# A change to a kernel

A Trainium2 kernel in raw Bass. Each change is traced through the code before it is run; then its result is given, and at the end why.

## The inputs

From the reference program:

~~~python
kernel_name = 'mk_gnn_resnorm_d1_gnn_r8_4a25e2'
_drawn_inputs = setup_inputs
def setup_inputs(seed: int=0):
    np.random.seed(seed)
    _w = jnp.asarray
    def _rec_inputs():
        import jax
        import jax.numpy as jnp
        _gk = jax.random.key(seed)
        x = -0.0005121 + 1.001 * jax.random.normal(jax.random.fold_in(_gk, 1), (12500, 64), jnp.float32)
        src = jax.random.randint(jax.random.fold_in(_gk, 2), (400000,), 0, 12500, jnp.int32)
        dst = jnp.minimum((12500 * jax.random.uniform(jax.random.fold_in(_gk, 3), (400000,)) ** 2.0).astype(jnp.int32), 99999)
        _o = jnp.argsort(dst, stable=True)
        src = src[_o]
        dst = dst[_o]
        edge_attr_64 = -8.16379e-05 + 0.999858 * jax.random.normal(jax.random.fold_in(_gk, 12), (400000, 64), jnp.float32)
        return (x, src, dst, edge_attr_64)
    x, src, dst, edge_attr_64 = _rec_inputs()
    def _L0_gnn_setup():
        import jax, jax.numpy as jnp
        import numpy as np
        N_NODES = 6250
        N_EDGES = 200000
        HID = 64
        key = jax.random.key(seed)
        ks = jax.random.split(key, 8)
        node_feat = jax.random.normal(ks[0], (N_NODES, HID), dtype=jnp.float32)
        edge_feat = jax.random.normal(ks[1], (N_EDGES, HID), dtype=jnp.float32)
        src = jax.random.randint(ks[2], (N_EDGES,), 0, N_NODES, dtype=jnp.int32)
        dst = jax.random.randint(ks[3], (N_EDGES,), 0, N_NODES, dtype=jnp.int32)
        s1 = 1.0 / np.sqrt(HID)
        s2 = 1.0 / np.sqrt(2 * HID)
        W1 = jax.random.uniform(ks[4], (HID, 2 * HID), jnp.float32, -s1, s1)
        b1 = jax.random.uniform(ks[5], (2 * HID,), jnp.float32, -s1, s1)
        W2 = jax.random.uniform(ks[6], (2 * HID, HID), jnp.float32, -s2, s2)
        b2 = jax.random.uniform(ks[7], (HID,), jnp.float32, -s2, s2)
        return {'node_feat': node_feat, 'edge_feat': edge_feat, 'src': src, 'dst': dst, 'W1': W1, 'b1': b1, 'W2': W2, 'b2': b2}
    _L0_gnn_all = _L0_gnn_setup()
    _L0_gnn_in = {k: v for k, v in _L0_gnn_all.items() if k in ('W1', 'b1', 'W2', 'b2')}
    del _L0_gnn_all
    return {'x': x, 'src': src, 'dst': dst, 'edge_attr_64': edge_attr_64, 'L0_gnn_W1': _L0_gnn_in['W1'], 'L0_gnn_b1': _L0_gnn_in['b1'], 'L0_gnn_W2': _L0_gnn_in['W2'], 'L0_gnn_b2': _L0_gnn_in['b2']}
def setup_inputs(seed=0):
    import zlib
    import numpy as np
    out = dict(_drawn_inputs(seed))
    spreads = {}
    factors = {'L0_gnn_b1': 3.143}
    for name, (base, spread) in spreads.items():
        noise = np.random.default_rng([zlib.crc32(name.encode()), seed]).standard_normal(out[name].shape)
        drawn = base * np.exp(spread * noise) if base else spread * noise
        out[name] = jnp.asarray(drawn.astype(out[name].dtype))
    for name, factor in factors.items():
        out[name] = (out[name] * factor).astype(out[name].dtype)
    return out
~~~

## The kernel

This version passes the check below. Parts that the changes do not touch are left out, as marked.

~~~python
import math
import numpy as np
from collections import namedtuple
from contextlib import ExitStack
import concourse.bass as bass
from concourse import mybir
P = 128
LN_EPS = 1e-5
PARTS = 3
TOP = 256
CROWS = 86
FINE = 16
RARE = 1e-7
Unit = namedtuple("Unit", "first width nodes block row passes")
Slot = namedtuple("Slot", "group col n width key_cols pieces")
Piece = namedtuple("Piece", "unit at cols opens closes")
def rare_above(mean, cap):
    if mean >= cap:
        return False
    term, total, k = math.exp(-mean + (cap + 1) * math.log(mean) - math.lgamma(cap + 2)), 0.0, cap + 1
    while term > 1e-30:
        total, k = total + term, k + 1
        term *= mean / k
    return total <= RARE
def plan(n_nodes, n_edges, counted, hi):
    before = lambda n: n_edges * math.sqrt(min(n, n_nodes) / n_nodes)
    spread = lambda e: math.sqrt(e * (1 - e / n_edges))
    end = 1
    while before(end) - 5.5 * spread(before(end)) < counted:
        end += 1
    def runs(n, w):
        d, t = before(n + w) - before(n), 1
        while not rare_above(d, P * t - (FINE - 1)):
            t += 1
        return t
    units, windows, n, block, row = [], [], 0, 0, 0
    while n < end:
        best = None
        for w, nodes in ((1, 5), (2, 4), (3, 3), (4, 4)):
# ... lines 40 to 43 left out
        _, w, nodes, ts = best
        if row + nodes > P:
            block, row = block + 1, 0
        units.append(Unit(n, w, nodes, block, row, tuple(ts)))
        n, row = n + nodes, row + nodes
    passes = []
# ... lines 50 to 55 left out
    while at < len(passes):
        width, n = passes[at][2], 1
        while (at + n < len(passes) and (at + n) % P and passes[at + n][2] == width and n < 10
               and (n + 1) * width * hi <= 10 * hi):
            n += 1
        pieces = []
        for k in range(n):
            u, col, _, first, last = passes[at + k]
            if not pieces or pieces[-1].unit != u:
                pieces.append(Piece(u, k, [], first, False))
            pieces[-1].cols.append(col)
            pieces[-1] = pieces[-1]._replace(closes=last)
        slots.append(Slot(at // P, at % P, n, width, width * hi, pieces))
        at += n
    groups = -(-at // P)
    ranges = []
    for g in range(groups):
        low, high = windows[g * P][0], windows[min(at, g * P + P) - 1][0]
        a = math.floor((before(low) - 5.5 * spread(before(low))) / FINE) - 1
        b = math.ceil((before(high) + 5.5 * spread(before(high))) / FINE) + 1
        ranges.append((max(0, a), min(counted // FINE, b)))
    return units, slots, windows, ranges
def narrow_chunks(n_nodes, n_edges, chunk, wide, most):
    before = lambda n: n_edges * math.sqrt(min(n, n_nodes) / n_nodes)
    count = 0
    while count < most:
        at = chunk * (count + 1)
        node = math.ceil(n_nodes * ((at + 5.5 * math.sqrt(at * (1 - at / n_edges))) / n_edges) ** 2)
        mean = before(node + wide) - before(node + 1)
        tail = mean - chunk
        if tail <= 0 or math.exp(-tail * tail / (2 * mean)) > RARE:
            break
        count += 1
    return count
def within(value, top):
    return value if isinstance(value, int) else value.with_bounds(min_val=0, max_val=top)
def timeline(units, slots, groups, gathered, counted):
    cost = [x.n * (195 + 92 * x.width) + 500 for x in slots]
    S, total = len(slots), sum(cost)
    FIRST, LAST = 90.0, 36.0 + 7.2 * gathered + 1.4 * groups
    begin, run = [], 0
    for c in cost:
        begin.append(FIRST + (LAST - FIRST) * run / total)
        run += c
    chunk = (LAST - 36.0) / gathered
    gathers_at = [[] for _ in range(S + 1)]
    s = 0
    for g in range(5 * gathered):
        while s < S and begin[s] < 36.0 + chunk * g / 5:
            s += 1
        gathers_at[s].append(divmod(g, 5))
    jobs = [(36.0 + chunk * (k + 1.4) + 6.0, "gather", k) for k in range(gathered)]
    jobs += [(70.0 + (LAST - 70.0) * (i + .5) / counted, "count", i) for i in range(counted)]
    jobs.sort()
    jobs_at = [[] for _ in range(S + 1)]
    s = 0
    for place, (t, kind, i) in enumerate(jobs):
        while s < S and begin[s] < t:
            s += 1
        jobs_at[s].append((place, kind, i))
    return gathers_at, jobs_at
def build(nc, x, src, dst, edge_attr, w1, b1, w2, b2, out):
    f32, i32, i16, bf16 = mybir.dt.float32, mybir.dt.int32, mybir.dt.int16, mybir.dt.bfloat16
    f16 = mybir.dt.float16
    ALU, ACT, AX = mybir.AluOpType, mybir.ActivationFunctionType, mybir.AxisListType
    N, D = x.shape
    E = src.shape[0]
    HID = w1.shape[1]
    TILES = 5
    CHUNK = P * TILES
    NCH = E // CHUNK
    ROWS = NCH // TILES
    ROW = TILES * CHUNK
    RT = TILES * TILES
    CCH = CROWS * TILES
    GCH = NCH - CCH
    COUNTED = CCH * CHUNK
    assert NCH * CHUNK == E and ROWS * TILES == NCH and ROWS <= P
    SHIFT = 6
    WIN = 1 << SHIFT
    NWIN = -(-N // WIN)
    SLIM = WIN // 2
    NARROW_ROWS = narrow_chunks(N, E, CHUNK, SLIM, CCH) // TILES
    width_of = lambda kind, i: SLIM if kind == "count" and i < NARROW_ROWS * TILES else WIN
    HI = -(-N // P)
    LOG_P = P.bit_length() - 1
    FH = 8
    FN = FH * P
    FB = N // FN
    FREST = HI - FB * FH
    LAST = N - (HI - 1) * P
    AGG = max(HI * P, N + WIN)
    assert FB % 2 == 0 and FREST == 2 and FREST * P <= 512
    FINES = ROW // FINE
    CFINE = CROWS * FINES
    UNITS, SLOTS, WINDOWS, RANGES = plan(N, E, COUNTED, HI)
    NU, NS, GROUPS = len(UNITS), len(SLOTS), len(RANGES)
    BLOCKS = UNITS[-1].block + 1
    assert UNITS[-1].first + UNITS[-1].nodes <= N and BLOCKS >= 4 and GROUPS <= P
    SPAN = max(b - a for a, b in RANGES)
    REC = 3 * FINE
    RUN = P // FINE
    PAD = max(0, max(RANGES[r // P][1] + RUN * j + RUN for r, (_, _, j) in enumerate(WINDOWS)) - CFINE)
    assert PAD <= 5 * P
    DENSE = [u for u, x in enumerate(UNITS) if max(x.passes) * P > TOP]
    LIST = GROUPS * P
    BLOCK_UNITS = [[u for u, x in enumerate(UNITS) if x.block == b] for b in range(BLOCKS)]
    BLOCK_ROWS = [sum(UNITS[u].nodes for u in us) for us in BLOCK_UNITS]
    BLOCK_NODE = [UNITS[us[0]].first for us in BLOCK_UNITS]
    UNIT_END = {p.unit: s for s, x in enumerate(SLOTS) for p in x.pieces if p.closes}
    BLOCK_END = [UNIT_END[us[-1]] for us in BLOCK_UNITS]
    PIECES = [(s, k) for s, x in enumerate(SLOTS) for k in range(len(x.pieces))]
    SLOT_PIECES = [sum(len(x.pieces) for x in SLOTS[:s + 1]) for s in range(NS)]
    UNIT_PIECES = {SLOTS[s].pieces[k].unit: n + 1 for n, (s, k) in enumerate(PIECES)}
    BANKS = 3
    GROUP_FIRST = [next(s for s, x in enumerate(SLOTS) if x.group == g) for g in range(GROUPS)]
    GROUP_LAST = [max(s for s, x in enumerate(SLOTS) if x.group == g) for g in range(GROUPS)]
    GATHERS_AT, JOBS_AT = timeline(UNITS, SLOTS, GROUPS, GCH, CCH)
    PLACE = {(kind, i): place for jobs in JOBS_AT for place, kind, i in jobs}
    at_slots = lambda pairs: {s: [g for t, g in pairs if t == s] for s in {t for t, _ in pairs}}
    EARLY_GROUPS = 2
    later = range(EARLY_GROUPS, GROUPS)
    SEARCH_LOAD = at_slots([(max(0, GROUP_FIRST[g] - 18), g) for g in later])
    SEARCH = at_slots([(max(0, GROUP_FIRST[g] - 11), g) for g in later])
    SUBTRACT = at_slots([(max(0, GROUP_FIRST[g] - 5), g) for g in later])
    TURN_TABLE = at_slots([(max(0, GROUP_FIRST[g] - 6), g) for g in later])
    MULTIPLY, TURN_SUMS, ADD_SUMS = {}, {}, {}
    for b in range(BLOCKS):
        s0, s1 = BLOCK_END[b] + 2, (BLOCK_END[b + 1] - 1 if b + 1 < BLOCKS else NS)
        s0, n = min(s0, NS), max(1, s1 - s0)
        for k in range(n):
            MULTIPLY.setdefault(min(s0 + k, NS), []).append((b, HI * k // n, HI * (k + 1) // n))
        TURN_SUMS.setdefault(min(s0 + n + 1, NS), []).append(b)
        ADD_SUMS.setdefault(min(s0 + n + 3, NS), []).append(b)
    XC = PARTS * D + 1
    LAG = 2
    AT_REGS = 16
    OSLOTS = 4
    RING = 3
    TABLES = 3
    GSLOTS, XSLOTS, CSLOTS = 10, 3, 6
    edge_v = edge_attr.rearrange("(c p j) f -> c p (j f)", p=P, j=TILES)
    src_v = src.rearrange("(t e) -> t e", t=ROWS)
    dst_v = dst.rearrange("(t e) -> t e", t=ROWS)
    x_v = x[0:(HI - 1) * P, :].rearrange("(h p) f -> p h f", p=P)
    src_c = src.rearrange("(c p j) -> c p j", p=P, j=TILES)
    out_v = out[0:(HI - 1) * P, :].rearrange("(h p) f -> p h f", p=P)
    record_dram = nc.dram_tensor("edge_records", (CFINE + PAD, REC), i16, kind="Internal").ap()
    most_dram = nc.dram_tensor("fine_most", (CFINE,), i16, kind="Internal").ap()
    chunk_dram = nc.dram_tensor("chunk_rows", (2, NCH), i32, kind="Internal").ap()
    with ExitStack() as ctx:
        def sb(name, shape, dt=f32):
            return ctx.enter_context(nc.sbuf_tensor(name, shape, dt))
        def sem(name):
            return ctx.enter_context(nc.semaphore(name))
        ident = sb("ident", [P, P])
        ident_h = sb("ident_h", [P, P], f16)
        iota_row = sb("iota_row", [P, WIN])
        iota_key = sb("iota_key", [P, 4 * HI], f16)
        iota_lo = sb("iota_lo", [P, P], f16)
# ... lines 216 to 221 left out
        degrees = sb("degrees", [P, BLOCKS])
        over = sb("over", [P, len(DENSE) + TILES])
        rel_t = sb("rel_t", [P, NCH * TILES], i16)
        idx_t = sb("idx_t", [P, GCH * TILES], i32)
        idx_redo = sb("idx_redo", [P, TILES], i32)
# ... lines 227 to 272 left out
        XH = HI // 2
# ... lines 274 to 285 left out
        counted_ps = ctx.enter_context(nc.psum_tensor("counted_ps", [P, 2048], f32))
# ... lines 287 to 291 left out
        chunk_ps = [ctx.enter_context(nc.psum_tensor(f"chunk_ps{k}", [P, 512], f32)) for k in range(2)]
        sums_ps = ctx.enter_context(nc.psum_tensor("sums_ps", [P, 512], f32))
        turn_ps = ctx.enter_context(nc.psum_tensor("turn_ps", [P, 512], f32))
# ... lines 295 to 319 left out
        gathered = [sem(f"gathered{s}") for s in range(XSLOTS)]
        mixed = sem("mixed")
        marked, summed, added = sem("marked"), sem("summed"), sem("added")
# ... lines 323 to 334 left out
        TURNED = {"idx": (in_chunk(src_f), [count_ps[0][:, 0:512], count_ps[0][:, 512:1024]], 4),
                  "rel": (in_chunk(rel), [count_ps[1][:, 0:512], count_ps[1][:, 512:1024]], 4)}
        def turns(name):
            _, banks, per = TURNED[name]
            for g, k in enumerate(range(0, RT, per)):
                n = min(per, RT - k)
                yield k, n, banks[g % 2][:, 0:n * ROWS].rearrange("p (k t) -> p k t", k=n)
        NTURNS = {name: len(list(turns(name))) for name in TURNED}
        ADDED = {}
# ... lines 344 to 352 left out
        ALL_ADDED = len(ADDED)
        assert ALL_ADDED == NCH + BLOCKS
        LISTS = 0
# ... lines 356 to 365 left out
        NLISTS = 2 * len(runs_of) + 2
        CONSTS = 9
        @block.sync
        def _(sp):
            sp.dma_start(src_i, src_v).then_inc(src_in, 16)
            sp.dma_start(dst_i, dst_v).then_inc(dst_in, 16)
            def load_gathered(k):
                s = k % GSLOTS
                sp.dma_start(gmsg[:, s * TILES * D:(s + 1) * TILES * D], edge_v[CCH + k]).then_inc(gin[s], 16)
            def load_counted(i):
                s = i % CSLOTS
                sp.dma_start(cmsg[:, s * TILES * D:(s + 1) * TILES * D], edge_v[i]).then_inc(cin[s], 16)
            def load_most(g):
                a, b = RANGES[g]
                if g >= 2:
                    sp.wait_ge(searched, g - 1)
                sp.dma_start(most_b[g % 2][:, 0:b - a],
                             most_dram[a:b].rearrange("(o n) -> o n", o=1).broadcast_to([P, b - a])).then_inc(most_in[g % 2], 16)
# ... lines 384 to 399 left out
            sp.wait_ge(most_made, 1)
            sp.dma_start(most_dram.rearrange("(t k) -> t k", t=CROWS), most[0:CROWS, :]).then_inc(most_out, 16)
            sp.wait_ge(records_made, 2)
            sp.dma_start(record_dram[0:CFINE, :].rearrange("(t b) k -> t (b k)", t=CROWS),
                         counts[0][0:CROWS, 0:FINES * REC].bitcast(i16)).then_inc(records_out, 16)
            sp.wait_ge(most_out, 16)
            for g in range(EARLY_GROUPS):
# ... lines 407 to 409 left out
            sp.wait_ge(x_pad, 1)
            sp.dma_start(x_all[0:LAST, (HI - 1) * D:], x[(HI - 1) * P:, :]).then_inc(x_in, 16)
            sp.wait_ge(chunk_made, 2)
            sp.dma_start(chunk_dram.rearrange("k (t s) -> t k s", t=ROWS), chunk_out[:, :, :]).then_inc(chunk_out_done, 16)
# ... lines 414 to 417 left out
            for s in range(NS + 1):
                for g in SEARCH_LOAD.get(s, []):
                    load_most(g)
                for place, kind, i in JOBS_AT[s]:
                    after = i + (GSLOTS if kind == "gather" else CSLOTS)
                    if after < (GCH if kind == "gather" else CCH):
                        sp.wait_ge(summed, place + 1)
                        if kind == "gather":
                            load_gathered(after)
# ... lines 427 to 436 left out
            def load_x(b, k):
                sp.dma_start(x_res[k], x_v[:, bass.ds(within(b * FH, (FB - 1) * FH), FH), :]).then_inc(x_res_in[k], 16)
# ... lines 439 to 441 left out
            def store(b, k):
                sp.wait_ge(out_ready, b + 1)
                sp.dma_start(out_v[:, bass.ds(within(b * FH, (FB - 1) * FH), FH), :], outb[k]).then_inc(stored[k], 16)
# ... lines 445 to 450 left out
            sp.dma_start(x_res[0][:, 0, :], x_v[:, HI - 2, :]).then_inc(x_res_in[0], 16)
            sp.dma_start(x_res[0][0:LAST, 1, :], x[(HI - 1) * P:, :]).then_inc(x_res_in[0], 16)
            store(FB - 2, 0)
            store(FB - 1, 1)
            sp.wait_ge(out_ready, FB + 1)
            sp.dma_start(out_v[:, HI - 2, :], outb[0][:, 0, :]).then_inc(stored[0], 16)
            sp.dma_start(out[(HI - 1) * P:, :], outb[0][0:LAST, 1, :]).then_inc(stored[0], 16)
            sp.wait_ge(stored[0], 16 * (FB // 2 + 2))
            sp.wait_ge(stored[1], 16 * (FB // 2))
        @block.gpsimd
        def _(pool):
# ... lines 462 to 464 left out
            nc.gpsimd.affine_select(out=ident[:, :], in_=ident[:, :], compare_op=ALU.not_equal, fill=1.0, base=0,
                                    pattern=[[-1, P]], channel_multiplier=1).then_inc(idents_made, 1)
            def iota(to, pattern, base, done):
                nc.gpsimd.iota(to, pattern=pattern, base=base, channel_multiplier=0,
                               allow_small_or_imprecise_dtypes=True).then_inc(done, 1)
# ... lines 470 to 487 left out
            nc.gpsimd.memset(degrees[:, :], 0.0).then_inc(degrees_zeroed, 1)
            nc.gpsimd.memset(over[:, len(DENSE):], 0.0).then_inc(over_zeroed, 1)
            pool.wait_ge(lists_moved, 32)
            nc.gpsimd.memset(x_all[:, (HI - 1) * D:], 0.0).then_inc(x_pad, 1)
            def gather(k, j):
                t = k % XSLOTS
                if k >= XSLOTS and j == 0:
                    pool.wait_ge(mixed, k - XSLOTS + 1)
                at, of = t * TILES + j, k * TILES + j
                pool.indirect_dma_start(xmsg[:, at * D:(at + 1) * D], None, x,
                                        bass.IndirectOffsetOnAxis(ap=idx_t[:, of:of + 1], axis=0)
                                        ).then_inc(gathered[t], 16)
            def mix(k):
                s, t = k % GSLOTS, k % XSLOTS
                pool.wait_ge(gin[s], 16 * (k // GSLOTS + 1))
                pool.wait_ge(gathered[t], 16 * TILES * (k // XSLOTS + 1))
                to = gmsg[:, s * TILES * D:(s + 1) * TILES * D]
                nc.gpsimd.tensor_tensor(to, to, xmsg[:, t * TILES * D:(t + 1) * TILES * D], ALU.add).then_inc(mixed, 1)
            def load_records(g):
                pool.wait_ge(run_ready, g + 1)
                pool.wait_ge(records_out, 32)
                if g >= 2:
                    pool.wait_ge(tables_turned, g - 1)
                pool.indirect_dma_start(records[g % 2][:, :], None, record_dram,
                                        bass.IndirectOffsetOnAxis(ap=run_at[g % 2][:, 0:1], axis=0)
                                        ).then_inc(records_in[g % 2], 16)
# ... lines 514 to 527 left out
            with pool.If(0 < redo):
                nc.gpsimd.iota(win_start, pattern=[[WIN, NWIN]], base=0, channel_multiplier=0,
                               allow_small_or_imprecise_dtypes=True).then_inc(redo_iota, 1)
                with pool.Fori(32, 32 * NCH + 1, 32) as due:
                    pool.wait_ge(consts_made, CONSTS)
                    pool.wait_ge(redo_in, due)
                    for j in range(TILES):
                        pool.indirect_dma_start(gmsg[:, j * D:(j + 1) * D], None, x,
                                                bass.IndirectOffsetOnAxis(ap=idx_redo[:, j:j + 1], axis=0),
                                                compute_op=ALU.add).then_inc(redo_gathered, 16)
            def normalize(b, k, n=FH, first=False):
                pool.wait_ge(rstd_ready, b + 1)
                if not first:
                    pool.wait_ge(stored[k], b * 8 - 8 * k)
                nc.gpsimd.tensor_tensor(outb[k][:, 0:n, :], cen[k][:, 0:n, :],
                                        rstd[k][:, 0:n].unsqueeze(2).broadcast_to([P, n, D]),
                                        ALU.mult).then_inc(out_ready, 1)
# ... lines 545 to 551 left out
        def _(act):
            act.wait_ge(src_in, 16)
            nc.scalar.copy(src_f, src_i).then_inc(src_copied, 1)
            def part(h, k):
                if k == 0:
                    act.wait_ge(x_in, 32)
                else:
                    act.wait_ge(rest[h], k)
                nc.scalar.copy(x_part(h, k),
                               x_half[h].rearrange("p (h f) -> p h f", h=XH)).then_inc(parted[h][k], 1)
            for g, (k, n, ps) in enumerate(turns("idx")):
                act.wait_ge(turned["idx"], g + 1)
                nc.scalar.copy(idx_t[:, :].rearrange("p (t k) -> p k t", k=RT)[:, k:k + n, :],
                               ps[:, :, CROWS:ROWS]).then_inc(taken["idx"], 1)
            act.wait_ge(taken["rel"], NTURNS["rel"])
            act.wait_ge(records_made, 2)
            act.wait_ge(consts_made, CONSTS)
            nc.scalar.copy(agg[:, :], zeros_b[:, 0:1].broadcast_to([D, AGG])).then_inc(agg_zeroed, 1)
            def copy_tables(g):
                act.wait_ge(tables_turned, g + 1)
                if g >= TABLES:
                    act.wait_ge(slot_made, GROUP_LAST[g - TABLES] + 1)
                nc.scalar.activation(tables[g % TABLES][:, :, :], turn_ps[:, 0:2 * P].unsqueeze(2).broadcast_to([P, 2 * P, 2]),
                                     ACT.Relu, bias=zero[:, 0:1]).then_inc(tables_copied, 1)
# ... lines 576 to 582 left out
            def keep_unit(u):
# ... lines 584 to 594 left out
                to = counts[unit.block % 2][:, :].rearrange("p (h r) -> p h r", r=P)[:, :, unit.row:unit.row + unit.nodes]
                nc.scalar.copy(to, ps.rearrange("p (n h) -> p h n", h=HI)).then_inc(unit_kept, 1)
                if u in DENSE:
                    act.wait_ge(unit_kept, u + 1)
# ... lines 599 to 601 left out
            def copy_sums(b):
                n = BLOCK_ROWS[b]
                act.wait_ge(block_summed, b + 1)
                if b >= 1:
                    act.wait_ge(sums_turned, b)
                else:
                    act.wait_ge(degrees_zeroed, 1)
                nc.scalar.copy(degrees[0:n, b:b + 1], sums_ps[0:n, XC - 1:XC])
                nc.scalar.copy(sums[0:n, 0:XC - 1], sums_ps[0:n, 0:XC - 1]).then_inc(sums_copied, 1)
# ... lines 611 to 626 left out
            def relu(b, k, n=FH, first=False):
                act.wait_ge(hid_summed, b + 1)
                if not first:
                    act.wait_ge(y_summed, b - 1)
                nc.scalar.activation(hid[k][:, 0:n * P], count_ps[k][:, 0:n * P], ACT.Relu,
                                     bias=b1_sb[:, 0:1]).then_inc(hid_ready, 1)
            def square(b, k, n=FH):
                act.wait_ge(cen_ready, b + 1)
                nc.scalar.activation(sq[k][:, 0:n, :], cen[k][:, 0:n, :], ACT.Square).then_inc(sq_ready, 1)
            def root(b, k, n=FH):
                act.wait_ge(var_ready, b + 1)
                nc.scalar.activation(std[k][:, 0:n], var[k][:, 0:n], ACT.Sqrt, bias=eps[:, 0:1],
                                     scale=1.0 / D).then_inc(std_ready, 1)
# ... lines 640 to 654 left out
        def _(dve):
            chain = [0]
            def link(ins):
                chain[0] += 1
                ins.then_inc(step, 1)
                dve.wait_ge(step, chain[0])
# ... lines 661 to 663 left out
            nc.vector.scalar_tensor_tensor(out=record_out[:, :, FINE:FINE + FINE // 2].bitcast(f16),
                                           in0=fine(hi_i[0:CROWS, :]), scalar=-float(P), in1=fine(src_i[0:CROWS, :]),
                                           op0=ALU.mult, op1=ALU.add).then_inc(records_made, 1)
            dve.wait_ge(dst_in, 16)
            nc.vector.tensor_reduce(most[:, :], fine(dst_i), axis=AX.X, op=ALU.max).then_inc(most_made, 1)
            nc.vector.scalar_tensor_tensor(out=record_out[:, :, 0:FINE], in0=fine(dst_i[0:CROWS, :]), scalar=float(HI),
                                           in1=fine(hi_i[0:CROWS, :]), op0=ALU.mult, op1=ALU.add).then_inc(records_made, 1)
            link(nc.vector.tensor_reduce(least[:, :], dst_i.rearrange("t (s e) -> t s e", s=TILES), axis=AX.X, op=ALU.min))
            nc.vector.tensor_tensor(rel.rearrange("t (s e) -> t s e", s=TILES), dst_i.rearrange("t (s e) -> t s e", s=TILES),
# ... lines 673 to 690 left out
            nc.vector.tensor_scalar(node_key[:, :], turn_ps[:, 0:GROUPS], float(HI), -1.0, ALU.mult,
                                    ALU.add).then_inc(list_kept, 1)
            nc.vector.tensor_copy(run_t[:, :], turn_ps[:, P:P + GROUPS]).then_inc(list_kept, 1)
            dve.wait_ge(list_kept, 3)
            def search(g):
                a, b = RANGES[g]
                dve.wait_ge(most_in[g % 2], 16 * (g // 2 + 1))
                nc.vector.tensor_scalar(less_b[:, 0:b - a], most_b[g % 2][:, 0:b - a], node_t[:, g:g + 1], 0.0, ALU.is_lt,
                                        ALU.add, accum_out=found[g % 2][:, 0:1]).then_inc(searched, 1)
                dve.wait_ge(searched, g + 1)
                if g >= 2:
                    dve.wait_ge(records_in[g % 2], 16 * (g // 2))
                nc.vector.scalar_tensor_tensor(out=run_at[g % 2][:, :], in0=found[g % 2][:, :], scalar=float(a),
                                               in1=run_t[:, g:g + 1], op0=ALU.add, op1=ALU.add).then_inc(run_ready, 1)
            def subtract(g):
                dve.wait_ge(records_in[g % 2], 16 * (g // 2 + 1))
                if g >= 2:
                    dve.wait_ge(tables_turned, g - 1)
                low = records[g % 2][:, :].bitcast(f16).rearrange("p (b k) -> p b k", k=REC)[:, :, 2 * FINE:REC]
                nc.vector.tensor_copy(lows[g % 2][:, :].rearrange("p (b e) -> p b e", e=FINE), low).then_inc(keys_ready, 1)
                of = records[g % 2][:, :].bitcast(f32).rearrange("p (b k) -> p b k", k=REC // 2)[:, :, 0:FINE]
                nc.vector.tensor_scalar(keys[g % 2][:, :].rearrange("p (b e) -> p b e", e=FINE), of, node_key[:, g:g + 1],
                                        float(8 * HI), ALU.subtract, ALU.min).then_inc(keys_ready, 1)
            for g in range(EARLY_GROUPS):
                search(g)
            for g, (k, n, ps) in enumerate(turns("rel")):
                dve.wait_ge(turned["rel"], g + 1)
                nc.vector.tensor_copy(rel_t[:, :].rearrange("p (t k) -> p k t", k=RT)[:, k:k + n, :],
# ... lines 719 to 725 left out
            nc.vector.tensor_copy(key_pairs, iota_key[:, :].bitcast(f32)).then_inc(iotas_set, 1)
            nc.vector.tensor_copy(lo_pairs, iota_lo[:, :].bitcast(f32)).then_inc(iotas_set, 1)
            nc.vector.tensor_copy(node_ps, iota_row[:, :]).then_inc(iotas_set, 1)
            dve.wait_ge(iotas_set, 3)
            def mark(place, kind, i):
                c = i if kind == "count" else CCH + i
                if place >= OSLOTS:
                    dve.wait_ge(summed, place - OSLOTS + 1)
                w = width_of(kind, i)
                nc.vector.tensor_tensor(
                    onehot[place % OSLOTS][:, 0:TILES * w].rearrange("p (j n) -> p j n", j=TILES),
                    node_ps[:, 0:w].unsqueeze(1).broadcast_to([P, TILES, w]),
                    rel_t[:, c * TILES:(c + 1) * TILES].unsqueeze(2).broadcast_to([P, TILES, w]),
                    ALU.is_equal).then_inc(marked, 1)
            JOB = {place: (kind, i) for jobs in JOBS_AT for place, kind, i in jobs}
            at_regs = {kind: [dve.alloc_register(f"at_{kind}{k}") for k in range(AT_REGS)] for kind in ("gather", "count")}
            def add(place):
                kind, i = JOB[place]
                if i % AT_REGS == 0:
                    c, upto = (i, CCH) if kind == "count" else (CCH + i, NCH)
                    n = min(AT_REGS, upto - c)
                    dve.load(at_regs[kind][0:n], least_row[:, c:c + n])
                at = dve.snap(at_regs[kind][i % AT_REGS], min_val=0, max_val=N - 1)
                number = ADDED["chunk", place]
                dve.wait_ge(summed, place + 1)
                if number > 1:
                    dve.wait_ge(added, number - 1)
                w = width_of(kind, i)
                to = agg[:, bass.ds(at, w)]
                nc.vector.tensor_tensor(to, to, chunk_ps[place % 2][0:D, 0:w], ALU.add).then_inc(added, 1)
            def add_sums(b):
                number, n, first = ADDED["block", b], BLOCK_ROWS[b], BLOCK_NODE[b]
                dve.wait_ge(sums_turned, b + 1)
                dve.wait_ge(added, number - 1)
                to = agg[:, first:first + n]
                nc.vector.tensor_tensor(to, to, turn_ps[0:D, 256:256 + n], ALU.add).then_inc(added, 1)
            def make_slot(s):
                slot = SLOTS[s]
                n, w = slot.n, slot.key_cols
                dve.wait_ge(tables_copied, slot.group + 1)
                if s >= RING:
                    dve.wait_ge(piece_used, SLOT_PIECES[s - RING])
                table = tables[slot.group % TABLES]
                nc.vector.tensor_tensor(
                    oh_lo[s % RING][:, 0:n * P].rearrange("p (k n o) -> p k n o", k=n, o=2),
                    lo_ps.rearrange("p (n o) -> p n o", o=2).unsqueeze(1).broadcast_to([P, n, P // 2, 2]),
                    table[:, P + slot.col:P + slot.col + n, :].unsqueeze(2).broadcast_to([P, n, P // 2, 2]), ALU.is_equal)
                nc.vector.tensor_tensor(
                    oh_key[s % RING][:, 0:n * w].rearrange("p (k n o) -> p k n o", k=n, o=2),
                    key_ps[:, 0:w].rearrange("p (n o) -> p n o", o=2).unsqueeze(1).broadcast_to([P, n, w // 2, 2]),
                    table[:, slot.col:slot.col + n, :].unsqueeze(2).broadcast_to([P, n, w // 2, 2]),
                    ALU.is_equal).then_inc(slot_made, 1)
            def take_part(h, k):
                dve.wait_ge(parted[h][k], 1)
                left = x_half[h].rearrange("p (h f) -> p h f", h=XH)
                nc.vector.tensor_tensor(left, left, x_part(h, k), ALU.subtract).then_inc(rest[h], 1)
            for s in range(NS + 1):
                for place, kind, i in JOBS_AT[s]:
                    mark(place, kind, i)
                    if place >= LAG:
                        add(place - LAG)
                if s == NS:
                    for place in range(NCH - LAG, NCH):
                        add(place)
                for g in SEARCH.get(s, []):
                    search(g)
                for g in SUBTRACT.get(s, []):
                    subtract(g)
                for b in ADD_SUMS.get(s, []):
# ... lines 795 to 803 left out
            dve.wait_ge(unit_kept, NU)
            dve.wait_ge(unit_checked, len(DENSE))
            dve.wait_ge(wide_seen, 1)
            dve.wait_ge(sums_copied, BLOCKS)
            dve.wait_ge(signs_made, 2)
            nc.vector.tensor_reduce(signs[:, 0:1], degrees[:, :], axis=AX.X, op=ALU.add).then_inc(signs_made, 1)
            nc.vector.tensor_reduce(signs[:, 1:2], over[:, :], axis=AX.X, op=ALU.max).then_inc(signs_made, 1)
            nc.vector.tensor_reduce(signs[96:97, 2:3], extra_row, axis=AX.X, op=ALU.max).then_inc(signs_made, 1)
            dve.wait_ge(signs_summed, 1)
            nc.vector.tensor_scalar(signs_row[:, 0:1], sums_ps[0:1, 256:257], float(COUNTED), None,
                                    ALU.not_equal).then_inc(redo_step, 1)
            nc.vector.tensor_reduce(signs_row[:, 1:2], sums_ps[0:1, 257:259], axis=AX.X, op=ALU.add).then_inc(redo_step, 1)
            dve.wait_ge(redo_step, 2)
            nc.vector.tensor_tensor(signs_row[:, 2:3], signs_row[:, 0:1], signs_row[:, 1:2], ALU.add).then_inc(redo_step, 1)
            dve.wait_ge(redo_step, 3)
            nc.vector.tensor_scalar(redo_i[:, :], signs_row[:, 2:3], 1.0, None, ALU.min).then_inc(redo_known, 1)
            dve.wait_ge(redo_known, 1)
            redo = dve.value_load(redo_i[0:1, 0:1], min_val=0, max_val=1)
            more = dve.alloc_register("extra_windows")
            extra_regs, least_regs = [dve.alloc_register("extra")], [dve.alloc_register("least")]
            with dve.If(0 < redo):
                dve.wait_ge(added, ALL_ADDED)
                nc.vector.memset(agg[:, :], 0.0).then_inc(redo_done, 1)
                dve.wait_ge(redo_done, 1)
                dve.wait_ge(redo_iota, 1)
                dve.reg_mov(more, 1)
                with dve.Fori(0, NCH) as c:
# ... lines 831 to 834 left out
                    with dve.Fori(0, extra + 1) as w:
                        due = dve.snap(more, min_val=1, max_val=NCH * NWIN)
                        nc.vector.scalar_tensor_tensor(
# ... lines 838 to 840 left out
                            in1=rel_t[:, bass.ds(c * TILES, TILES)].unsqueeze(2).broadcast_to([P, TILES, WIN]),
                            op0=ALU.add, op1=ALU.is_equal).then_inc(redo_marked, 1)
                        dve.wait_ge(redo_summed, due)
                        to = agg[:, bass.ds((first_at + w * WIN).with_bounds(min_val=0, max_val=N - 1), WIN)]
                        nc.vector.tensor_tensor(to, to, chunk_ps[0][0:D, 0:WIN], ALU.add).then_inc(redo_added, 1)
                        dve.wait_ge(redo_added, due)
                        dve.reg_add(more, more, 1)
                    nc.vector.memset(signs_row[:, 3:4], 0.0).then_inc(redo_done, 1)
            def center(b, k, n=FH):
                dve.wait_ge(y_summed, b + 1)
                dve.wait_ge(x_res_in[k], b * 8 + (16 - 8 * k) if n == FH else b * 8 + 32)
                y = chunk_ps[k][:, 0:n * D].rearrange("p (h f) -> p h f", h=n)
                nc.vector.tensor_tensor(res[k][:, 0:n, :], y, x_res[k][:, 0:n, :], ALU.add).then_inc(res_ready, 1)
                dve.wait_ge(res_ready, b + 1)
                nc.vector.tensor_reduce(tot[k][:, 0:n], res[k][:, 0:n, :], axis=AX.X, op=ALU.add).then_inc(tot_ready, 1)
                dve.wait_ge(tot_ready, b + 1)
                nc.vector.scalar_tensor_tensor(
                    out=cen[k][:, 0:n, :], in0=tot[k][:, 0:n].unsqueeze(2).broadcast_to([P, n, D]),
                    scalar=-1.0 / D, in1=res[k][:, 0:n, :], op0=ALU.mult, op1=ALU.add).then_inc(cen_ready, 1)
            def variance(b, k, n=FH):
                dve.wait_ge(sq_ready, b + 1)
                nc.vector.tensor_reduce(var[k][:, 0:n], sq[k][:, 0:n, :], axis=AX.X, op=ALU.add).then_inc(var_ready, 1)
            def invert(b, k, n=FH):
                dve.wait_ge(std_ready, b + 1)
                nc.vector.reciprocal(rstd[k][:, 0:n], std[k][:, 0:n]).then_inc(rstd_ready, 1)
            def recenter(b, k, n=FH):
                dve.wait_ge(out_ready, b - 1)
                center(b, k, n)
# ... lines 869 to 883 left out
        def _(pe):
            pe.wait_ge(idents_made, 2)
            def turn(name):
                flat, _, _ = TURNED[name]
                for g, (k, n, ps) in enumerate(turns(name)):
                    if g >= 2:
                        pe.wait_ge(taken[name], g - 1)
                    for i in range(n):
                        s, j = divmod(k + i, TILES)
                        tr = nc.tensor.transpose(ps[:, i, :], flat[0:ROWS, s, j, :], ident[0:ROWS, 0:ROWS])
                    tr.then_inc(turned[name], 1)
            pe.wait_ge(src_copied, 1)
            turn("idx")
            pe.wait_ge(list_read, 2)
            for k in range(2):
                tr = nc.tensor.transpose(turn_ps[:, k * P:k * P + GROUPS], list_f[k], ident[0:GROUPS, 0:GROUPS])
            tr.then_inc(list_turned, 1)
            pe.wait_ge(rel_made, 1)
            turn("rel")
            pe.wait_ge(list_kept, 3)
            def turn_table(g, added_sums=0):
                pe.wait_ge(keys_ready, 2 * g + 2)
                pe.wait_ge(idents_made, 3)
                if g:
                    pe.wait_ge(tables_copied, g)
                if added_sums:
                    pe.wait_ge(added, added_sums)
                nc.tensor.transpose(turn_ps[:, 0:P], keys[g % 2][:, :], ident[:, :])
                nc.tensor.matmul(turn_ps[:, P:2 * P], lows[g % 2][:, :], ident_h[:, :], start=True, stop=True).then_inc(tables_turned, 1)
            for g in range(EARLY_GROUPS):
                turn_table(g)
            pe.wait_ge(taken["rel"], NTURNS["rel"])
            pe.wait_ge(taken["idx"], NTURNS["idx"])
            def product(place, kind, i):
                if kind == "count":
                    s = i % CSLOTS
                    rows_at = cmsg[:, s * TILES * D:(s + 1) * TILES * D]
                    pe.wait_ge(cin[s], 16 * (i // CSLOTS + 1))
                else:
                    s = i % GSLOTS
                    rows_at = gmsg[:, s * TILES * D:(s + 1) * TILES * D]
                    pe.wait_ge(mixed, i + 1)
                if place >= 2:
                    pe.wait_ge(added, ADDED["chunk", place - 2])
                pe.wait_ge(marked, place + 1)
                w = width_of(kind, i)
                for j in range(TILES):
                    mm = nc.tensor.matmul(chunk_ps[place % 2][0:D, 0:w], rows_at[:, j * D:(j + 1) * D],
                                          onehot[place % OSLOTS][:, j * w:(j + 1) * w], start=(j == 0),
                                          stop=(j == TILES - 1))
                mm.then_inc(summed, 1)
            def count_slot(s):
                slot = SLOTS[s]
                pe.wait_ge(slot_made, s + 1)
                for piece in slot.pieces:
                    u = piece.unit
                    if piece.opens and u >= BANKS:
                        pe.wait_ge(unit_kept, u - BANKS + 1)
                        if u - BANKS in DENSE:
                            pe.wait_ge(unit_checked, DENSE.index(u - BANKS) + 1)
                    for k, col in enumerate(piece.cols):
                        n = piece.at + k
                        mm = nc.tensor.matmul(unit_ps[u % BANKS][:, col:col + slot.key_cols],
                                              oh_lo[s % RING][:, n * P:(n + 1) * P],
                                              oh_key[s % RING][:, n * slot.key_cols:(n + 1) * slot.key_cols],
                                              start=(piece.opens and k == 0), stop=False, skip_group_check=True)
                    mm.then_inc(piece_used, 1)
            def multiply(b, h0, h1):
                n = BLOCK_ROWS[b]
                if h0 == 0:
                    for h in range(2):
                        pe.wait_ge(parted[h][PARTS - 1], 1)
                    pe.wait_ge(x_ones, 1)
                    pe.wait_ge(unit_kept, BLOCK_UNITS[b][-1] + 1)
                    if b:
                        pe.wait_ge(sums_copied, b)
                for h in range(h0, h1):
                    mm = nc.tensor.matmul(sums_ps[0:n, 0:XC], counts[b % 2][:, h * P:h * P + n],
                                          x_parts[:, h * XC:(h + 1) * XC], start=(h == 0), stop=(h == HI - 1))
                if h1 == HI:
                    mm.then_inc(block_summed, 1)
            def turn_sums(b, tables_due):
                n = BLOCK_ROWS[b]
                pe.wait_ge(sums_copied, b + 1)
                pe.wait_ge(tables_copied, tables_due)
                if b:
                    pe.wait_ge(added, ADDED["block", b - 1])
                for k in range(PARTS):
                    mm = nc.tensor.matmul(turn_ps[0:D, 256:256 + n], sums[0:n, k * D:(k + 1) * D], ident[0:n, 0:n],
                                          start=(k == 0), stop=(k == PARTS - 1))
                mm.then_inc(sums_turned, 1)
            tables_due, last_turned = EARLY_GROUPS, None
            for s in range(NS + 1):
                for job in JOBS_AT[s]:
                    product(*job)
                for g in TURN_TABLE.get(s, []):
                    turn_table(g, 0 if last_turned is None else ADDED["block", last_turned])
                    tables_due = g + 1
                if s < NS:
                    count_slot(s)
                for b, h0, h1 in MULTIPLY.get(s, []):
                    multiply(b, h0, h1)
                for b in TURN_SUMS.get(s, []):
                    turn_sums(b, tables_due)
                    last_turned = b
            pe.wait_ge(weights_in, 64)
            pe.wait_ge(added, ALL_ADDED)
            pe.wait_ge(unit_kept, NU)
            pe.wait_ge(signs_made, 5)
            nc.tensor.matmul(sums_ps[0:1, 256:259], ones_f[:, :], signs[:, :], start=True, stop=True).then_inc(signs_summed, 1)
            pe.wait_ge(redo_known, 1)
            redo = pe.value_load(redo_i[0:1, 0:1], min_val=0, max_val=1)
            more = pe.alloc_register("extra_windows_pe")
            extra_reg = [pe.alloc_register("extra_pe")]
            with pe.If(0 < redo):
                pe.reg_mov(more, 1)
                with pe.Fori(0, NCH) as c:
                    pe.wait_ge(redo_gathered, c * (16 * TILES) + 16 * TILES)
                    pe.load(extra_reg, extra_row[:, bass.ds(c, 1)])
                    extra = pe.snap(extra_reg[0], min_val=0, max_val=NWIN - 1)
                    with pe.Fori(0, extra + 1) as w:
                        pe.wait_ge(redo_marked, pe.snap(more, min_val=1, max_val=NCH * NWIN))
                        for j in range(TILES):
                            mm = nc.tensor.matmul(chunk_ps[0][0:D, 0:WIN], gmsg[:, j * D:(j + 1) * D],
                                                  onehot[0][:, j * WIN:(j + 1) * WIN], start=(j == 0), stop=(j == TILES - 1))
                        mm.then_inc(redo_summed, 1)
                        pe.reg_add(more, more, 1)
                pe.wait_ge(redo_done, NCH + 1)
                nc.tensor.matmul(sums_ps[:, 0:1], ones_b[:, :], ones_b[:, 0:1], start=True, stop=True)
            def hidden(b, k, n=FH, first=False):
                if not first:
                    pe.wait_ge(hid_ready, b - 1)
                for o in range(0, n * P, 512):
                    m = min(512, n * P - o)
                    mm = nc.tensor.matmul(count_ps[k][:, o:o + m], w1_sb[:, :], agg[:, bass.ds(within(b * FN + o, AGG - m), m)],
                                          start=True, stop=True)
                mm.then_inc(hid_summed, 1)
            def project(b, k, n=FH, first=False):
                pe.wait_ge(hid_ready, b + 1)
                if not first:
                    pe.wait_ge(res_ready, b - 1)
                for part in range(PARTS):
                    nc.tensor.matmul(chunk_ps[k][:, 0:n * D], ones_b[0:1, :],
                                     b2_parts[:, part:part + 1, :].broadcast_to([1, n, D]), start=(part == 0), stop=False,
                                     skip_group_check=True)
                for i in range(n):
                    mm = nc.tensor.matmul(chunk_ps[k][:, i * D:(i + 1) * D], hid[k][:, i * P:(i + 1) * P], w2_sb[:, :],
                                          start=False, stop=(i == n - 1), skip_group_check=True)
                mm.then_inc(y_summed, 1)
            hidden(0, 0, first=True)
            hidden(1, 1, first=True)
# ... lines 1035 to 1046 left out
INPUTS = ["x", "src", "dst", "edge_attr_64", "L0_gnn_W1", "L0_gnn_b1", "L0_gnn_W2", "L0_gnn_b2"]
def kernel(**inputs):
# ... lines 1049 to 1052 left out
    for name in INPUTS:
        a = np.ascontiguousarray(inputs[name])
        arrays[f"in_{name}"] = a
        args.append(nc.dram_tensor(f"in_{name}", a.shape, mybir.dt.from_np(a.dtype), kind="ExternalInput").ap())
    shape = inputs["x"].shape
    args.append(nc.dram_tensor("out_nodes", shape, mybir.dt.float32, kind="ExternalOutput").ap())
# ... lines 1059 to 1062 left out
~~~

## The check

Each version is built for the chip and then run in the instruction-level simulator with its race detector on. The run must end, and the outputs must be finite and agree with the reference within bounds. A version can fail by a data race, a semaphore race, a deadlock, NaN or inf, wrong values, a read of memory that it has not written, or a refusal by the build. The simulator fills memory that was never written with NaN and refuses most reads of bytes that still belong to an earlier tile.

## Change 1, to the kernel above

~~~diff
--- before.py
+++ after.py
@@ -8,7 +8,7 @@
 LN_EPS = 1e-5
 PARTS = 3
 TOP = 256
-CROWS = 86
+CROWS = 90
 FINE = 16
 RARE = 1e-7
 Unit = namedtuple("Unit", "first width nodes block row passes")
@@ -92,7 +92,7 @@
 def timeline(units, slots, groups, gathered, counted):
     cost = [x.n * (195 + 92 * x.width) + 500 for x in slots]
     S, total = len(slots), sum(cost)
-    FIRST, LAST = 90.0, 36.0 + 7.2 * gathered + 1.4 * groups
+    FIRST, LAST = 90.0, 36.0 + 7.4 * gathered + 1.4 * groups
     begin, run = [], 0
     for c in cost:
         begin.append(FIRST + (LAST - FIRST) * run / total)
@@ -109,7 +109,8 @@
     jobs.sort()
     jobs_at = [[] for _ in range(S + 1)]
     s = 0
-    for place, (t, kind, i) in enumerate(jobs):
+    for place, (_, kind, i) in enumerate(jobs):
+        t = jobs[min(place | 1, len(jobs) - 1)][0]
         while s < S and begin[s] < t:
             s += 1
         jobs_at[s].append((place, kind, i))
@@ -185,8 +186,11 @@
         s0, n = min(s0, NS), max(1, s1 - s0)
         for k in range(n):
             MULTIPLY.setdefault(min(s0 + k, NS), []).append((b, HI * k // n, HI * (k + 1) // n))
-        TURN_SUMS.setdefault(min(s0 + n + 1, NS), []).append(b)
-        ADD_SUMS.setdefault(min(s0 + n + 3, NS), []).append(b)
+        to = min(s0 + n + 2, NS)
+        while to < NS and any(t in TURN_TABLE for t in range(to, to + 4)):
+            to += 1
+        TURN_SUMS.setdefault(to, []).append(b)
+        ADD_SUMS.setdefault(min(to + 3, NS), []).append(b)
     XC = PARTS * D + 1
     LAG = 2
     AT_REGS = 16
@@ -747,12 +751,12 @@
                     dve.load(at_regs[kind][0:n], least_row[:, c:c + n])
                 at = dve.snap(at_regs[kind][i % AT_REGS], min_val=0, max_val=N - 1)
                 number = ADDED["chunk", place]
-                dve.wait_ge(summed, place + 1)
+                dve.wait_ge(summed, min(place | 1, NCH - 1) + 1)
                 if number > 1:
                     dve.wait_ge(added, number - 1)
                 w = width_of(kind, i)
                 to = agg[:, bass.ds(at, w)]
-                nc.vector.tensor_tensor(to, to, chunk_ps[place % 2][0:D, 0:w], ALU.add).then_inc(added, 1)
+                nc.vector.tensor_tensor(to, to, chunk_ps[place // 2 % 2][0:D, place % 2 * WIN:place % 2 * WIN + w], ALU.add).then_inc(added, 1)
             def add_sums(b):
                 number, n, first = ADDED["block", b], BLOCK_ROWS[b], BLOCK_NODE[b]
                 dve.wait_ge(sums_turned, b + 1)
@@ -923,12 +927,12 @@
                     s = i % GSLOTS
                     rows_at = gmsg[:, s * TILES * D:(s + 1) * TILES * D]
                     pe.wait_ge(mixed, i + 1)
-                if place >= 2:
-                    pe.wait_ge(added, ADDED["chunk", place - 2])
+                if place >= 4:
+                    pe.wait_ge(added, ADDED["chunk", place // 2 * 2 - 3])
                 pe.wait_ge(marked, place + 1)
                 w = width_of(kind, i)
                 for j in range(TILES):
-                    mm = nc.tensor.matmul(chunk_ps[place % 2][0:D, 0:w], rows_at[:, j * D:(j + 1) * D],
+                    mm = nc.tensor.matmul(chunk_ps[place // 2 % 2][0:D, place % 2 * WIN:place % 2 * WIN + w], rows_at[:, j * D:(j + 1) * D],
                                           onehot[place % OSLOTS][:, j * w:(j + 1) * w], start=(j == 0),
                                           stop=(j == TILES - 1))
                 mm.then_inc(summed, 1)
@@ -976,6 +980,11 @@
             for s in range(NS + 1):
                 for job in JOBS_AT[s]:
                     product(*job)
+                late = {b for b, _, _ in MULTIPLY.get(s, [])}
+                for b in TURN_SUMS.get(s, []):
+                    if b not in late:
+                        turn_sums(b, tables_due)
+                        last_turned = b
                 for g in TURN_TABLE.get(s, []):
                     turn_table(g, 0 if last_turned is None else ADDED["block", last_turned])
                     tables_due = g + 1
@@ -984,8 +993,8 @@
                 for b, h0, h1 in MULTIPLY.get(s, []):
                     multiply(b, h0, h1)
                 for b in TURN_SUMS.get(s, []):
-                    turn_sums(b, tables_due)
-                    last_turned = b
+                    if b in late:
+                        turn_sums(b, tables_due)
             pe.wait_ge(weights_in, 64)
             pe.wait_ge(added, ALL_ADDED)
             pe.wait_ge(unit_kept, NU)
~~~

### Trace

1. Hunks in order.
 - `CROWS` goes 86 to 90. It touches the record and `most` slices, `idx_t`, `CCH`, `GCH`, `COUNTED`, and the plan's size.
 - `timeline`: factor 7.2 becomes 7.4.
 - `timeline`: both jobs of a pair (2q, 2q+1) take the second one's time.
 - `TURN_SUMS` and `ADD_SUMS` move later and avoid `TURN_TABLE` slots.
 - `add`: waits for both products of the pair and reads `chunk_ps[place // 2 % 2]` at column 0 or 64.
 - `product`: writes the same place and waits on an earlier `added`.
 - PE slot loop: `turn_sums` runs before `turn_table` unless its multiply is in the same slot.

2. Sizes. NCH = 400000/640 = 625, ROWS = 125, CCH = 450 (was 430), GCH = 175 (was 195).
 - `idx_t` has 875 columns = 25 × 35, and `ps[:, :, CROWS:ROWS]` has 35 rows per k, so the shapes match.
 - COUNTED = 288000 and CFINE = 90 × 200 = 18000. Row slices `[0:90]` start at partition 0 and stay below the row written as `signs[96:97, ...]`.
 - The plan's `end` grows from about 5990 to about 6550 nodes, below N. That adds four or five blocks and a few groups, well under `GROUPS <= P`.
 - `idx_t` shrinks by 400 bytes per partition; `degrees` grows by a few tens of bytes at most. Most allocations are left out, so no total can be formed.
 - `narrow_chunks` stops where 31 nodes no longer hold 640 edges with margin, near node 5000, below both old and new counts, so raising `most` should change nothing. Gather chunks keep width 64.

3. Do two products in one bank destroy each other? Place 0 writes bank 0 columns 0:64, place 1 columns 64:128 (narrow: 64:96). Each starts with `start=(j == 0)`. The Trainium skill's PSUM page says `first_mm` clears written-bits over the whole bank for the quadrants, but not the data. Place 0's five matmuls are all issued before place 1's first, and matmuls complete in program order. So the cleared bits belong to a finished sum, and its data stays.

4. Can the vector engine read a bank while PE writes its other half? That would be a bank collision. `add(0)` waits for `summed` ≥ min(1, 624)+1 = 2, so both products are finished. `add(1)` also waits for 2.
 - Reuse: place 4 (bank 0) waits for `ADDED["chunk", 1]`; place 5 has 5//2*2-3 = 1, the same. Places 2 and 3 use bank 1 fresh.
 - Middle trip: places 300 and 301 (pair 150, bank 0) wait for chunk 297, the second of pair 148. Chunk 296 is added before it, since `add` waits for `added` ≥ number-1.
 - Last: place 624 is alone in pair 312; `min(625, 624)+1` = 625 is reachable, and it waits for chunk 621. No overlap remains.

5. Does waiting for the partner stall? With LAG = 2, `mark(p)` then `add(p-2)`, p even, needs `summed` ≥ p, products 0 to p-1, all marked earlier. Product p-1 waits for chunk p-5, which the vector engine added at mark p-3. For odd p, `add(p-2)` needs p-1, no more. `mark` waits for place-3, unchanged and satisfied. At `s == NS`, adds 623 and 624 need `summed` 624|1 limits: 623 needs 624 and 624 needs 625. All products are issued before any later PE wait.

6. A wider cycle: `turn_table(g)` on PE stands at slot T = first-6 and waits for `keys_ready`. `subtract(g)` stands at T+1 on the vector engine, after that slot's marks and adds. If slot T+1 held two pairs, the later pair's `add(p-2)` would need a product that PE issues only in slot T+1. Can that occur?
 - Count jobs are spaced (LAST-70)/450. With about 37 groups, LAST ≈ 36+1295+52 = 1383, so the spacing is near 2.9. Gathers are near 7.7 apart, so the seconds of successive pairs are at least about 2.9 apart.
 - The longest slot costs 10 × 287 + 500 = 3370, scaled by roughly 1290/1.9 million, about 2.3.
 - The total is estimated because part of `plan` is omitted, but the margin is fair. The old code had the analogous limit of two jobs in such a slot.
 - Slot 0 takes about twelve early jobs, but later groups' subtract and turn slots lie well above it, and slot NS holds no table turn.

7. `turn_sums` and `turn_table` share the single `turn_ps` bank. Early `turn_sums(b)` waits for `tables_copied` ≥ `tables_due`, so ACT has finished reading columns 0:256. Then `last_turned = b`, and the next `turn_table` waits for `ADDED["block", b]`. Is that add reachable? It is at vector slot to+3, and the loop forces no `TURN_TABLE` in to..to+3, so T ≥ to+4. PE standing at T has issued products and counts through T-1, enough for `make_slot(to+2)` (needs slot to-1) and for adds in slot to+3. That wait can be met.

8. Late blocks do not set `last_turned`. That matters only if a `turn_table` follows. A block is late only when its multiply and turn share a slot; to ≥ s0+n+2, whereas multiply ends at s0+n-1, so sharing requires clamping at NS. NS has no `TURN_TABLE`. If the last block's multiply falls in NS, the preceding block is turned early there, then the last one after its multiply, so block order is kept. `add_sums` entries are appended in block order too.

9. Does moving `turn_sums` ahead of `count_slot(to)` wedge against ACT? It needs `sums_copied` ≥ b+1 and the last tables copied. Formerly it ran at the end of slot s0+n+1; now it runs at the start of s0+n+2 or later, so the same counts are already issued, plus that slot's products. The ACT slot loop (lines 611 to 626) and the body filling `ADDED` (344 to 352) are left out, so the placement of `copy_sums` cannot be read. Delaying by up to four further slots leaves `multiply(b+1)` unaffected: it waits for `sums_copied`, and `copy_sums(b+1)` waits for `sums_turned` ≥ b+1, which comes before that multiply ends about a dozen slots later.

10. Other users. SP reloads on `summed` ≥ place+1, still after that product. The redo uses `chunk_ps[0]` only after `added` reaches `ALL_ADDED`, and `project` follows it on PE. Register loads go by kind and i, still sequential; the new operand's columns reach at most 128 of 512. Vector output stays in SBUF with one PSUM input, legal.

11. Weighing: no printed line shows a race or a cycle. The riskiest new access is the vector read of half a bank beside PE's other half, closed by `dve.wait_ge(summed, min(place | 1, NCH - 1) + 1)` together with the `place // 2 * 2 - 3` wait. The residual risk is a deadlock through the unseen ACT order or job density. The forecast is a pass.

Verdict before the run: it passes the check (chance of passing: 80 in 100).

### Result

The version passed the check. It also gave the right result on a Trainium2 chip.

## Why change 1 passed

A near version deadlocked:

~~~text
DeadlockException: Deadlock detected!
simulate(): machine quiescent with 5 timeline(s) still parked — deadlock:
  Core 0: PE waits for ACT, ACT waits for PE.
  The program has branches, so an instruction said to be still to come may never run.
  Core 0: PE is stuck at I-38599 (EventSemaphore, just before kernel.py:976): sums_copied (Sem156) is 51 and must be >= 52. ACT I-8946 (TensorCopy, kernel.py:614) would add 1, but comes 2 instructions after I-8944, where ACT is stuck.
[cut]
~~~

From that version to this one:

~~~diff
--- before.py
+++ after.py
@@ -93,5 +93,5 @@
     cost = [x.n * (195 + 92 * x.width) + 500 for x in slots]
     S, total = len(slots), sum(cost)
-    FIRST, LAST = 90.0, 36.0 + 7.2 * gathered + 1.4 * groups
+    FIRST, LAST = 90.0, 36.0 + 7.4 * gathered + 1.4 * groups
     begin, run = [], 0
     for c in cost:
@@ -981,7 +981,9 @@
                 for job in JOBS_AT[s]:
                     product(*job)
+                late = {b for b, _, _ in MULTIPLY.get(s, [])}
                 for b in TURN_SUMS.get(s, []):
-                    turn_sums(b, tables_due)
-                    last_turned = b
+                    if b not in late:
+                        turn_sums(b, tables_due)
+                        last_turned = b
                 for g in TURN_TABLE.get(s, []):
                     turn_table(g, 0 if last_turned is None else ADDED["block", last_turned])
@@ -991,4 +993,7 @@
                 for b, h0, h1 in MULTIPLY.get(s, []):
                     multiply(b, h0, h1)
+                for b in TURN_SUMS.get(s, []):
+                    if b in late:
+                        turn_sums(b, tables_due)
             pe.wait_ge(weights_in, 64)
             pe.wait_ge(added, ALL_ADDED)
~~~

The easiest place to break is slot `NS`. If the last block closes in slot `NS - 1`, then `s0 = min(s0, NS)` and `n = max(1, s1 - s0)` put its whole multiply in slot `NS`, and `to = min(s0 + n + 2, NS)` puts its `turn_sums` there too. `turn_sums(b)` starts with `pe.wait_ge(sums_copied, b + 1)`. `copy_sums(b)` on ACT first waits `act.wait_ge(block_summed, b + 1)`, which only that block's `multiply` raises. So on PE's queue the multiply must stand ahead of the turn.

The near version ran every `turn_sums` of a slot ahead of its multiplies. Its message fits: `sums_copied` is 51 and must be 52, which is `turn_sums(51)`. The copy at I-8946 that would raise it lies behind I-8944, where ACT waits for PE. I-8944 is likely the wait for `block_summed` at 52, since `multiply(51)` stood later in PE's order; the message does not name that semaphore.

Here `late = {b for b, _, _ in MULTIPLY.get(s, [])}` holds such a block back, and `if b in late` turns it after the multiplies. Block 50 is still turned first, as `copy_sums(51)` needs through `sums_turned`. The rule comes from the code's waits. The other line that differs, the factor 7.4 in `timeline`, moves the modelled times of slots, gathers and jobs and does not reorder a turn against its multiply.

The shared `chunk_ps` banks are ordered by the pair wait in `add` and the `place // 2 * 2 - 3` wait in `product`.

The trace in hindsight. The forecast was right. Step 8 decided it: sharing a slot "requires clamping at NS", and there the last block is turned "after its multiply". It did not add that the reverse order deadlocks, and step 11 named the bank read as the riskiest access instead.

Step 6 rested on an estimated cost total, since part of `plan` is left out. Step 9 rested on the unprinted ACT slot loop and the guess of a dozen slots. The simulator run settles both for this build: it ended without deadlock. The trace had no second fault to resolve. The correct result on the chip was reported separately; the simulator pass does not establish it.

To carry over. When work is moved earlier within a slot of a PE schedule whose slot numbers are clamped with `min(..., NS)`, check the clamped slot: whatever raises the moved wait, through the other engine, must still be issued before it on the same queue.
